# A change to a kernel

A Trainium2 kernel in raw Bass. Each change is traced through the code before it is run; then its result is given, and at the end why.

## The inputs

From the reference program:

~~~python
kernel_name = 'mk_xattn_ffn_d1_seqx_r4_f5fc03'
~~~

The reference program's inputs, by name, type and shape:

~~~text
x: float32 [8, 256, 512]
ctx_2048: float32 [8, 256, 512]
L0_xattn_Wi: float32 [1536, 16]
L0_xattn_bi: float32 [16]
L0_xattn_Wf: float32 [1536, 16]
L0_xattn_bf: float32 [16]
L0_xattn_ln_scale: float32 [512]
L0_ffn_gate_up_packed: int32 [2816, 64]
L0_ffn_gate_up_scales: float16 [4, 2816]
L0_ffn_down_packed: int32 [512, 176]
L0_ffn_down_scales: float16 [11, 512]
~~~

## The kernel

This version passes the check below. Parts that the changes do not touch are left out, as marked.

~~~python
from contextlib import ExitStack
import concourse.bass as bass
from concourse import mybir
F32 = mybir.dt.float32
F16 = mybir.dt.float16
I32 = mybir.dt.int32
ALU = mybir.AluOpType
ACT = mybir.ActivationFunctionType
AX = mybir.AxisListType
P = 128
B, S, E, NH = 8, 256, 512, 16
DH = E // NH
PAIRS = B // 2
TT = 2 * S // P
KT = E // P
HG = P // DH
I = 1408
FT = I // P
GU = 2 * FT
NW = E // 8
DW = I // 8
BLKS = 2
UNITS = 2 * KT
PX = 1024.0
EPS_LN = 1e-5
EPS = 1e-6
FP4_SCALE = 16384.0
SIGN_MASK = 0x80008000 - (1 << 32)
MAGN_MASK = 0x0E000E00
VAR_MAX = 1e38
RSQRT_START = float(0x5F3759DF)
GROWS = DH + NH
SCORES_AT = tuple(2 * u + 1 for u in range(UNITS))
SCORES = {h: u for u, h in enumerate(SCORES_AT)}
EXPS = {h - 2: u for u, h in enumerate(SCORES_AT) if u}
MASKS = {0: 0, **EXPS}
# ... lines 37 to 43 stand in the diff
PARTS = ((0, 1), (2,), (3,))
BEFORE_TURNS, BEFORE_BACK = 5, 5
GU_PREP = {0: range(5), 1: range(5, 7), 2: range(7, 9), 3: range(9, FT)}
DN_PREP = {6: range(4), 7: range(4, 8), 8: range(8, FT)}
DN_WORDS_AT = 2
class Chain:
    def __init__(self, eng, sem):
        self.eng, self.sem, self.per, self.n, self.base = eng, sem, None, 0, 0
    def start(self, p):
        if self.per is None and self.n:
            self.per = self.n
        self.base = 0 if self.per is None else p * self.per
# ... lines 56 to 64 left out
def xattn_ffn(nc, x, ctx, Wi, bi, Wf, bf, ln_scale, gu_packed, gu_scales, dn_packed, dn_scales, out):
# ... lines 66 to 68 left out
    negm_dram = nc.dram_tensor("negm_dram", (2 * NH, S), F32, kind="Internal").ap()
    es = ExitStack()
    with es:
        def sb(name, shape, dt=F32):
            return es.enter_context(nc.sbuf_tensor(name, shape, dt))
        def sem(name):
            return es.enter_context(nc.semaphore(name))
# ... lines 76 to 78 left out
        bias_col = sb("bias_col", [GROWS, 1])
        ln_row = sb("ln_row", [P, E])
        w_gate = sb("w_gate", [P, 3 * KT, GROWS])
        gu_val = sb("gu_val", [P, GU, KT, P], F16)
        w_down = sb("w_down", [P, FT, E])
        gu_scale = sb("gu_scale", [P, KT * GU])
        dn_scale = sb("dn_scale", [P, FT * KT])
        sc_raw = sb("sc_raw", [KT * GU, P], F16)
        dsc_raw = sb("dsc_raw", [FT * KT, P], F16)
        x_sb = sb("x_sb", [P, TT, E])
        x_res = sb("x_res", [P, TT, E])
        ctx_sb = sb("ctx_sb", [P, TT, E])
# ... lines 91 to 99 stand in the diff
        later = sb("later", [P, 2, HG, DH + 1])
        decay = sb("decay", [P, 2, NH])
        yT = sb("yT", [P, 2, KT, TT * P], F16)
        ffn = sb("ffn", [P, 8, TT * P])
        th = sb("th", [P, 2, TT * P])
        hT = sb("hT", [P, FT, TT * P])
        gates = negm[0:NH, 0].rearrange("q h s -> q (h s)").rearrange("q (g s) -> q g s", g=2)
        am = negm[0:NH, 1].rearrange("q h s -> q (h s)").rearrange("q (g s) -> q g s", g=2)
        lf = negm[0:NH, 2:4].rearrange("q u h s -> q (u h s)").rearrange("q (g s) -> q g s", g=4)
        nm = sb("nm", [NH, TT * P])
        aT = sb("aT", [P, 2, 2 * NH])
        floor = sb("floor", [P, 2, 2, NH])
# ... lines 112 to 116 left out
        vmean = sb("vmean", [P, 2, TT * NH])
        hn = sb("hn", [P, 4, TT * NH])
        hr = sb("hr", [P, TT * NH])
# ... lines 120 to 123 left out
            "p (o w) -> p o w", o=GU)
        dn_words = th[:].rearrange("p a b -> p (a b)").bitcast(I32)[:, 0:KT * DW].rearrange(
            "p (o w) -> p o w", o=KT)
        bits = yT[:].rearrange("p a b c -> p (a b c)").bitcast(I32)
        gu_bits = hT[:].rearrange("p a b -> p (a b)").bitcast(I32).rearrange(
            "p (o w i) -> p o w i", o=GU, i=4)
        gu_fp4 = hT[:].rearrange("p a b -> p (a b)").bitcast(F16).rearrange(
            "p (o k) -> p o k", o=GU)
        dn_bits = ffn[:].rearrange("p a b -> p (a b)").bitcast(I32)[:, 0:KT * 4 * DW].rearrange(
            "p (o w i) -> p o w i", o=KT, i=4)
        dn_fp4 = ffn[:].rearrange("p a b -> p (a b)").bitcast(F16)[:, 0:KT * I].rearrange(
            "p (o g w i h) -> p o i g w h", o=KT, g=FT, i=4, h=2)
# ... lines 136 to 142 stand in the diff
        po = es.enter_context(nc.psum_tensor("po", [P, 512], F32))
        pm = pq[:, 2]
        def spare(q, h):
            if isinstance(q, int) and q == PAIRS - 1:
                return h % 2 == 1
            return h == 0 or h % 2 == 1 and h >= SPARE
        def bank(q, h, g):
            if spare(q, h):
                return pq[:, g] if g < 3 else po[:]
            return pf[:, g]
        def bank_y(p, n):
            if isinstance(p, int) and p == 0:
                return pq[:, n % 2]
            return pq[:, 2] if n % 2 == 0 else po[:]
# ... lines 157 to 165 left out
        const_ready = sem("const_ready")
# ... lines 167 to 181 left out
        var1_ready = sem("var1_ready")
        rstd1_ready = sem("rstd1_ready")
        xn_ready = sem("xn_ready")
        vmean_ready = sem("vmean_ready")
        v_ready = sem("v_ready")
        xT_done = sem("xT_done")
        xT_read = sem("xT_read")
        g_done = sem("g_done")
        absf_ready = sem("absf_ready")
        softp_ready = sem("softp_ready")
        nm_ready = sem("nm_ready")
        am_ready = sem("am_ready")
# ... lines 194 to 200 stand in the diff
        state_ready = sem("state_ready")
        later_ready = sem("later_ready")
        o_whole = sem("o_whole")
        exp_done = sem("exp_done")
        mask_done = sem("mask_done")
        prod_done = sem("prod_done")
        pv_done = sem("pv_done")
        o_read = sem("o_read")
        osq_ready = sem("osq_ready")
        oscaled = sem("oscaled")
        hvar_ready = sem("hvar_ready")
        ols_ready = sem("ols_ready")
# ... lines 213 to 220 left out
        t_ready = sem("t_ready")
        tsum_ready = sem("tsum_ready")
        acc_ready = sem("acc_ready")
# ... lines 224 to 235 left out
        def _(sp):
            def load_ctx(p):
                if not (isinstance(p, int) and p == 0):
# ... lines 239 to 244 left out
            def load_xg(p, q):
                if q is not None:
                    sp.wait_ge(acc_ready, 4 * FT * q + 4 * FT)
                elif p > 0:
# ... lines 249 to 260 left out
            def spread_negm(p):
                sp.wait_ge(nm_ready, p + 1)
                take_wait(sp)
                if not (isinstance(p, int) and p == 0):
# ... lines 265 to 277 left out
            def load_units(units):
                for u in units:
                    hg, b = u // 2, u % 2
                    r = b * NH + hg * HG
                    sp.dma_start(negm[:, u % 4].rearrange("q h s -> q (h s)"),
                                 negm_dram[r:r + HG, :].rearrange("h s -> (h s)").partition_broadcast(P)
# ... lines 284 to 311 left out
            for i, w in enumerate((Wi, Wf)):
                sp.dma_start(w_gate[:, :, i * DH:i * DH + NH], w.rearrange("(k q) h -> q k h", q=P)
                             ).then_inc(s_const, 16)
            for i, v in enumerate((bi, bf)):
                sp.dma_start(bias_col[i * DH:i * DH + NH], v.rearrange("(h o) -> h o", o=1)
# ... lines 317 to 326 left out
                iteration(p, p - 1, p + 1)
            iteration(PAIRS - 1, PAIRS - 2, None)
            iteration(None, PAIRS - 1, None)
        @block.gpsimd
        def _(pool):
            def setup():
                pool.memset(ident[:], 0.0).then_inc(const_ready, 1)
                pool.wait_ge(const_ready, 1)
                pool.affine_select(out=ident[:], in_=ident[:], compare_op=ALU.not_equal, fill=1.0, base=0,
                                   pattern=[[-1, P]], channel_multiplier=1).then_inc(const_ready, 1)
                pool.wait_ge(const_ready, 2)
# ... lines 338 to 355 stand in the diff
            def centre_v(p):
                pool.wait_ge(vmean_ready, p + 1)
                pool.wait_ge(s_ctx, 16 * p + 16)
                if not (isinstance(p, int) and p == 0):
                    pool.wait_ge(pv_done, UNITS * p)
                for tt in range(TT):
                    m = vmean[:, 1, tt * NH:(tt + 1) * NH].unsqueeze(2).to_broadcast([P, NH, DH])
                    pool.tensor_tensor(v_sb[:, tt, :, 0:DH],
                                       ctx_sb[:, tt].rearrange("q (h d) -> q h d", d=DH), m, ALU.add
                                       ).then_inc(v_ready, 1)
# ... lines 366 to 383 stand in the diff
                for tt in range(TT):
                    pool.wait_ge(osq_ready, 2 * p + 1 + tt // 2)
                    o = tok[:, tt, :, 0:DH]
                    pool.tensor_tensor(o, o, ln_row[:].rearrange("q (h d) -> q h d", d=DH), ALU.mult
                                       ).then_inc(ols_ready, 1)
                pool.wait_ge(s_x, 16 * p + 16)
                for tt in range(TT):
                    pool.wait_ge(oscaled, TT * p + tt + 1)
                    xt = x_sb[:, tt].rearrange("q (h d) -> q h d", d=DH)
                    pool.tensor_tensor(xt, xt, tok[:, tt, :, 0:DH], ALU.add).then_inc(x1_ready, 1)
            def norm2(p):
                pool.wait_ge(var2_ready, p + 1)
                pool.tensor_tensor(rs[:, 1], vv[:, 1], neghalf[:, 0:TT], ALU.pow).then_inc(rstd2_ready, 1)
            def sum_t(q, h):
                pool.wait_ge(t_ready, 4 * FT * q + 2 * h + 2)
                t = ffn[:, 2 * (h % 2)]
                pool.tensor_tensor(t, t, ffn[:, 2 * (h % 2) + 1], ALU.add).then_inc(tsum_ready, 1)
            def gated(q, j):
                pool.wait_ge(acc_ready, 4 * FT * q + 4 * j + 4)
                pool.wait_ge(gg_ready, FT * q + j + 1)
                pool.tensor_tensor(hT[:, j], ffn[:, 6 + j % 2], th[:, j % 2], ALU.mult
                                   ).then_inc(h_ready, 1)
            def down(q, part):
                pool.wait_ge(ms_ready, 3 * q + part + 1)
                c = slice(PARTS[part][0], PARTS[part][-1] + 1)
# ... lines 409 to 441 left out
            centre_v(0)
            iteration(0, None, 1)
            for p in range(1, PAIRS - 1):
                iteration(p, p - 1, p + 1)
            iteration(PAIRS - 1, PAIRS - 2, None)
            iteration(None, PAIRS - 1, None)
        @block.scalar
        def _(act):
            chain = Chain(act, act_g)
            def read_xT(p, half):
                for m in range(half * KT, half * KT + KT):
# ... lines 453 to 460 stand in the diff
                chain.start(p)
                act.wait_ge(absf_ready, p + 1)
                chain.link(act.activation(lf[:, 1], lf[:, 0], ACT.Exp, scale=-1.0))
                act.activation(lf[:, 2], lf[:, 1], ACT.Ln, bias=1.0).then_inc(softp_ready, 1)
            def floors(p):
                act.wait_ge(aT_ready, p + 1)
                if not (isinstance(p, int) and p == 0):
                    act.wait_ge(hvar_ready, p)
                act.activation(floor[:].rearrange("q b c h -> q c b h"),
                               pm[:, 4 * NH:8 * NH].rearrange("q (c b h) -> q c b h", c=2, b=2),
                               ACT.Exp).then_inc(floor_ready, 1)
                act.activation(decay[:].rearrange("q b h -> q (b h)"), pm[:, 8 * NH:10 * NH], ACT.Exp
                               ).then_inc(floor_ready, 1)
            def exps(p, u):
                hg, b = u // 2, u % 2
                act.wait_ge(s_negm[u % 4], 32 * p + 16 * (u // 4) + 16)
                act.wait_ge(aT_ready, p + 1)
                if u >= 2:
                    act.wait_ge(pv_done, UNITS * p + u - 1)
                elif not (isinstance(p, int) and p == 0):
                    act.wait_ge(hvar_ready, p)
# ... lines 482 to 488 stand in the diff
                hg, b = u // 2, u % 2
                act.wait_ge(pv_done, UNITS * p + u + 1)
                act.activation(tok[:, 2 * b:2 * b + 2, hg * HG:(hg + 1) * HG, :].rearrange(
                                   "q c h d -> q c (h d)"),
                               po[:, 0:2 * HG * (DH + 1)].rearrange("q (c n) -> q c n", c=2),
                               ACT.Copy).then_inc(o_read, 1)
            def squares(p, b):
                act.wait_ge(o_whole, UNITS * p + UNITS - 1 + b)
                act.wait_ge(pv_done, UNITS * p + UNITS - 1 + b)
                g = slice(b * 2 * NH, (b + 1) * 2 * NH)
                act.activation(osq[:, g], tok[:].rearrange("q t h d -> q (t h) d")[:, g, 0:DH], ACT.Square
                               ).then_inc(osq_ready, 1)
            def read_yT(p):
                for n in range(KT):
                    act.wait_ge(yT_done, KT * p + n + 1)
                    if n == 0 and not (isinstance(p, int) and p == 0):
                        act.wait_ge(pu_done, 8 * FT * p)
                    act.activation(yT[:, 0, n], bank_y(p, n), ACT.Copy).then_inc(yh_ready, 1)
            def scale_t(q, h):
                o = h // 2 + h % 2 * FT
                if h >= 2:
                    act.wait_ge(acc_ready, 4 * FT * q + 2 * h - 3)
                for g in range(2):
                    act.wait_ge(pu_done, 8 * FT * q + 4 * h + g + 1)
                    act.activation(ffn[:, 2 * (h % 2) + g], bank(q, h, g), ACT.Copy,
                                   scale=gu_scale[:, g * GU + o:g * GU + o + 1]).then_inc(t_ready, 1)
            def tanh(q, j):
                act.wait_ge(acc_ready, 4 * FT * q + 4 * j + 2)
# ... lines 517 to 547 left out
            def iteration(p, q, n):
                for h in range(GU):
                    if q is not None:
                        scale_t(q, h)
                    elif h % 2 == 0 and h > 0:
# ... lines 553 to 591 left out
            iteration(0, None, 1)
            for p in range(1, PAIRS - 1):
                iteration(p, p - 1, p + 1)
            iteration(PAIRS - 1, PAIRS - 2, None)
            iteration(None, PAIRS - 1, None)
        @block.tensor
        def _(pe):
            def turn_x(p, half):
                first = isinstance(p, int) and p <= 1
                for m in range(half * KT, half * KT + KT):
                    n = TURNS[m]
# ... lines 603 to 609 stand in the diff
                    if m == KT:
                        pe.wait_ge(xn_ready, p + 1)
                    if m >= 2:
                        pe.wait_ge(xT_read, 2 * KT * p + m - 1)
                    for tt in range(TT):
                        c = slice((n % KT) * P, (n % KT + 1) * P)
                        src = xg[:, tt, c] if n < KT else ctx_sb[:, tt, c]
                        last = pe.transpose(pq[:, m % 2, tt * P:(tt + 1) * P], src, ident[:])
                    last.then_inc(xT_done, 1)
            def gate_sums(p):
                pe.wait_ge(xT_read, 2 * KT * (p + 1))
                if isinstance(p, int) and p == 0:
                    pe.wait_ge(wg_ready, 1)
                elif not (isinstance(p, int) and p == 1):
                    pe.wait_ge(yh_ready, KT * p)
                    pe.wait_ge(yl_ready, KT * p)
                for k in range(2 * KT):
                    last = pe.matmul(pm[0:GROWS, :], w_gate[:, k], xT[:, k],
                                     start=(k == 0), stop=(k == 2 * KT - 1))
                last.then_inc(g_done, 1)
            def turn_back(p):
                pe.wait_ge(am_ready, 2 * p + 2)
                take_wait(pe)
                for w in range(2):
                    for c in range(2):
                        for b in range(2):
                            k = (2 * (2 * w + c) + b) * NH
                            last = pe.transpose(pm[:, k:k + NH], am[:, w, b * S + c * P:b * S + (c + 1) * P],
                                                ident[0:NH, 0:NH])
                for b in range(2):
# ... lines 640 to 661 stand in the diff
                    pe.wait_ge(t_ready, 4 * FT * q + 2)
                pe.matmul(pq[:, 1, 0:HG * (DH + 1)], ctx_sb[:, 2 * b, hg * P:(hg + 1) * P],
                          vw[:, u % 2].rearrange("q h d -> q (h d)"), start=True, stop=True
                          ).then_inc(st_done, 1)
            def values(p, q, u):
                hg, b = u // 2, u % 2
                if u == 0 and q is not None:
                    pe.wait_ge(acc_ready, 4 * FT * q + 2)
                if u == 0:
                    pe.wait_ge(v_ready, TT * p + TT)
                if u > 0:
# ... lines 673 to 684 stand in the diff
                          ).then_inc(pv_done, 1)
            def turn_y(p):
                pe.wait_ge(yn_ready, p + 1)
# ... lines 688 to 694 stand in the diff
                    if n >= 2:
                        pe.wait_ge(yh_ready, KT * p + n - 1)
                        pe.wait_ge(yl_ready, KT * p + n - 1)
                    for tt in range(TT):
                        last = pe.transpose(bank_y(p, n)[:, tt * P:(tt + 1) * P],
                                            yn[:, tt, n * P:(n + 1) * P], ident[:])
                    last.then_inc(yT_done, 1)
            def ffn_up(q, h):
                if h == 0:
                    pe.wait_ge(yh_ready, KT * q + KT)
                    pe.wait_ge(yl_ready, KT * q + KT)
                prev = h - 1 if h and spare(q, h - 1) == spare(q, h) else h - 2
                if spare(q, h) and h == 0:
                    pe.wait_ge(xT_read, 2 * KT * (q + 2))
                    pe.wait_ge(floor_ready, 2 * (q + 2))
# ... lines 710 to 716 stand in the diff
                    if spare(q, h) and (prev < 0 or not spare(q, prev)):
                        pass
                    elif prev < 0 or spare(q, prev) != spare(q, h):
                        pe.wait_ge(o_ready, TT * q + g + 1)
                    elif g < 2:
                        pe.wait_ge(t_ready, 4 * FT * q + 2 * prev + 1 + g)
                    else:
                        pe.wait_ge(acc_ready, 4 * FT * q + 2 * prev - 1 + g)
                    for part in range(2):
                        last = pe.matmul(bank(q, h, g), gu_val[:, h // 2 + h % 2 * FT, g], yT[:, part, g],
                                         start=(part == 0), stop=(part == 1))
                    last.then_inc(pu_done, 1)
            def down(q, tt, js):
                if tt == 0 and js[0] == 0:
                    pe.wait_ge(t_ready, 4 * FT * (q + 1) - 2)
                if tt == 2 and js[0] == 0:
                    pe.wait_ge(acc_ready, 4 * FT * (q + 1) - 2)
                for j in js:
                    if tt == 0:
                        pe.wait_ge(h_ready, FT * q + j + 1)
                    last = pe.matmul(pf[:, tt], hT[:, j, tt * P:(tt + 1) * P], w_down[:, j],
                                     start=(j == 0), stop=(j == FT - 1))
                if js[-1] == FT - 1:
                    last.then_inc(dn_done, 1)
            def prepare(j):
                if j == 0:
                    pe.wait_ge(const_ready, 6)
# ... lines 744 to 747 left out
                for n in GU_PREP.get(j, ()):
# ... lines 749 to 753 left out
                    for o in range(2):
                        for g in range(KT):
                            k = (o * KT + g) * P
                            last = pe.transpose(
# ... lines 758 to 760 left out
                    last.then_inc(gut_done, 1)
                for n in DN_PREP.get(j, ()):
# ... lines 763 to 767 left out
                    for o in range(KT):
                        last = pe.transpose(
                            pf[:, n % 4, o * P:(o + 1) * P],
                            dn_f32[:, o, n * P:(n + 1) * P],
                            ident[:])
                    last.then_inc(dnt_done, 1)
            def iteration(p, q, n):
                for h in range(GU):
                    if q is not None:
                        ffn_up(q, h)
                    elif h % 2 == 0 and h > 0:
# ... lines 779 to 792 stand in the diff
                    down(q, 2, range(BEFORE_TURNS))
                if n is not None:
                    turn_x(n, 0)
                if p is not None and q is not None:
                    turn_y(p)
                if n is not None:
                    turn_x(n, 1)
                    gate_sums(n)
                if q is not None:
                    down(q, 2, range(BEFORE_TURNS, FT))
                    down(q, 3, range(BEFORE_BACK))
# ... lines 804 to 809 left out
            pe.wait_ge(const_ready, 6)
# ... lines 811 to 822 left out
        def _(dve):
# ... lines 824 to 835 left out
                    return
                g1.wait()
                dve.tensor_scalar(vv[:, 0], mv[:, 0, :, 1], EPS_LN, None, ALU.add).then_inc(var1_ready, 1)
            def norm1(p):
                dve.wait_ge(rstd1_ready, p + 1)
                for tt in range(TT):
                    last = dve.tensor_scalar(xg[:, tt], xg[:, tt], mv[:, 0, tt, 0:1], rs[:, 0, tt:tt + 1],
                                             ALU.subtract, ALU.mult)
                last.then_inc(xn_ready, 1)
            def v_means(p):
                dve.wait_ge(s_ctx, 16 * p + 16)
# ... lines 847 to 861 stand in the diff
                if isinstance(p, int) and p == 0:
                    dve.wait_ge(s_const, 16 * 7)
                f = slice(DH, DH + NH)
                g2.link(dve.tensor_scalar(gates[:, 1], pm[f, :], bias_col[f], None, ALU.add))
                dve.scalar_tensor_tensor(lf[:, 0], gates[:, 1], -1.0, gates[:, 1], ALU.mult, ALU.max
                                         ).then_inc(absf_ready, 1)
                g2.link(dve.tensor_scalar(gates[:, 0], pm[0:NH, :], bias_col[0:NH], None, ALU.add))
            def scans(p):
                dve.wait_ge(softp_ready, p + 1)
                g2.link(dve.scalar_tensor_tensor(lf[:, 3], gates[:, 1], 0.0, lf[:, 2], ALU.min, ALU.subtract))
                batches = slice(0, S), slice(S, 2 * S)
# ... lines 873 to 882 left out
                if not (isinstance(p, int) and p == 0):
                    dve.wait_ge(s_nm, 16 * p)
                dve.tensor_scalar(nm[:], lf[:, 2], -1.0, None, ALU.mult).then_inc(nm_ready, 1)
                dve.wait_ge(nm_ready, p + 1)
                for b in range(2):
                    c = slice(b * S + P, (b + 1) * S)
                    g2.inc(dve.tensor_scalar(lf[:, 0, c], nm[:, c], nm[:, b * S + P - 1:b * S + P], None,
                                             ALU.subtract))
                g2.wait()
                dve.scalar_tensor_tensor(am[:, 1], lf[:, 2], -1.0, lf[:, 1], ALU.mult, ALU.subtract
                                         ).then_inc(am_ready, 1)
# ... lines 894 to 907 stand in the diff
                dve.tensor_tensor(state[:, u % 2], pq[:, 1, 0:HG * (DH + 1)].rearrange(
                    "q (h d) -> q h d", h=HG), own_rows[:], ALU.mult).then_inc(state_ready, 1)
            def later_part(p, u):
                hg, b = u // 2, u % 2
                dve.wait_ge(pv_done, UNITS * p + u + 1)
                if u == 0:
                    dve.wait_ge(floor_ready, 2 * p + 2)
                dve.tensor_tensor(later[:, u % 2], pq[:, 1, HG * (DH + 1):2 * HG * (DH + 1)].rearrange(
                                      "q (h d) -> q h d", h=HG),
                                  decay[:, b, hg * HG:(hg + 1) * HG].unsqueeze(2).to_broadcast(
                                      [P, HG, DH + 1]), ALU.mult).then_inc(later_ready, 1)
            def add_later(p, u):
                hg, b = u // 2, u % 2
                dve.wait_ge(o_read, UNITS * p + u + 1)
                dve.wait_ge(later_ready, UNITS * p + u + 1)
                o = tok[:, 2 * b + 1, hg * HG:(hg + 1) * HG, :]
                dve.tensor_tensor(o, o, later[:, u % 2], ALU.add).then_inc(o_whole, 1)
            def post(p):
# ... lines 926 to 929 left out
                link(dve.scalar_tensor_tensor(hn[:, 0], sums[:, :, DH], -1.0, sums[:, :, DH],
                                              ALU.mult, ALU.max))
# ... lines 932 to 934 left out
                link(dve.tensor_tensor(hn[:, 2], hn[:, 1], hn[:, 1], ALU.mult))
                dve.wait_ge(osq_ready, 2 * p + 2)
                link(dve.tensor_reduce(hn[:, 0], osq, AX.X, ALU.add))
                link(dve.tensor_scalar(hn[:, 1], hn[:, 0], 1.0 / DH, None, ALU.mult))
                dve.scalar_tensor_tensor(hn[:, 3], hn[:, 2], EPS, hn[:, 1], ALU.mult, ALU.add
# ... lines 940 to 944 left out
                link(dve.tensor_scalar(hr[:].bitcast(I32), hn[:, 0].bitcast(I32), -1.0, RSQRT_START,
                                       ALU.mult, ALU.add))
                for _ in range(3):
                    link(dve.tensor_tensor(hn[:, 0], hr[:], hr[:], ALU.mult))
                    link(dve.scalar_tensor_tensor(hn[:, 1], hn[:, 0], -0.5, hn[:, 3], ALU.mult, ALU.mult))
                    link(dve.scalar_tensor_tensor(hr[:], hn[:, 1], 1.5, hr[:], ALU.add, ALU.mult))
                for tt in range(TT):
                    dve.wait_ge(ols_ready, TT * p + tt + 1)
                    o = tok[:, tt, :, 0:DH]
                    r = hr[:, tt * NH:(tt + 1) * NH].unsqueeze(2).to_broadcast([P, NH, DH])
                    dve.tensor_tensor(o, o, r, ALU.mult).then_inc(oscaled, 1)
# ... lines 956 to 961 left out
            def norm2(p):
                dve.wait_ge(rstd2_ready, p + 1)
                po_steps.link(dve.tensor_scalar(rk[:], rs[:, 1], PX, None, ALU.mult))
                for tt in range(TT):
                    last = dve.tensor_scalar(yn[:, tt].rearrange("q (w i h) -> q w h i", i=4, h=2),
                                             x_sb[:, tt].rearrange("q (w h i) -> q w h i", i=4, h=2),
                                             mv[:, 1, tt, 0:1], rk[:, tt:tt + 1], ALU.subtract, ALU.mult)
                last.then_inc(yn_ready, 1)
# ... lines 970 to 974 left out
            def ffn_up(q, h, p, u):
                j, w = h // 2, h % 2
                o = j + w * FT
                if u is not None:
                    products(p, u, (0,))
# ... lines 980 to 984 left out
                dve.scalar_tensor_tensor(acc, bank(q, h, 2), gu_scale[:, 2 * GU + o:2 * GU + o + 1],
                                         ffn[:, 2 * w], ALU.mult, ALU.add).then_inc(acc_ready, 1)
                dve.wait_ge(pu_done, 8 * FT * q + 4 * h + 4)
                dve.wait_ge(acc_ready, 4 * FT * q + 2 * h + 1)
                dve.scalar_tensor_tensor(acc, bank(q, h, 3), gu_scale[:, 3 * GU + o:3 * GU + o + 1],
                                         acc, ALU.mult, ALU.add).then_inc(acc_ready, 1)
                if u is not None:
                    products(p, u, (1,))
                    keep_state(p, u)
            def gate(q, j):
                dve.wait_ge(th_ready, FT * q + j + 1)
                dve.scalar_tensor_tensor(th[:, j % 2], th[:, j % 2], 1.0, ffn[:, 4 + j % 2],
                                         ALU.add, ALU.mult).then_inc(gg_ready, 1)
            def down(q, part):
                tiles = PARTS[part]
                c = slice(tiles[0], tiles[-1] + 1)
                dve.wait_ge(ss_ready, TT * q + tiles[-1] + 1)
                dve.tensor_scalar(ms[:, c], ssq[:, c], 1.0 / E, EPS, ALU.mult, ALU.add).then_inc(ms_ready, 1)
                dve.wait_ge(yr_ready, 3 * q + part + 1)
                dve.wait_ge(s_res, 16 * q + 16)
                for tt in tiles:
                    dve.scalar_tensor_tensor(x_res[:, tt], pf[:, tt], yr[:, tt:tt + 1], x_res[:, tt],
                                             ALU.mult, ALU.add).then_inc(o_ready, 1)
# ... lines 1008 to 1012 left out
            def decode(words, dst, a, bb, i):
                step(dve.tensor_scalar(a, words, 12 - 4 * i, SIGN_MASK, ALU.logical_shift_left,
                                       ALU.bitwise_and))
                if i < 3:
                    step(dve.tensor_scalar(bb, words, 9 - 4 * i, MAGN_MASK, ALU.logical_shift_left,
                                           ALU.bitwise_and))
                else:
                    step(dve.tensor_scalar(bb, words, 3, MAGN_MASK, ALU.logical_shift_right,
                                           ALU.bitwise_and))
                step(dve.tensor_tensor(dst(i), a, bb, ALU.bitwise_or))
                if i == 3:
# ... lines 1024 to 1030 stand in the diff
                dve.wait_ge(s_words, 32)
                o = slice(j * FT, (j + 1) * FT)
                a, bb = (bits[:, k * FT * NW:(k + 1) * FT * NW].rearrange("q (o w) -> q o w", o=FT)
                         for k in range(2))
                for i in range(4):
                    decode(gu_words[:, o], lambda i: gu_bits[:, o, :, i], a, bb, i)
            def prepare_down(j):
                if j < 4:
                    dve.wait_ge(xT_done, 2 * KT)
                    a, bb = (bits[:, k * KT * DW:(k + 1) * KT * DW].rearrange("q (o w) -> q o w", o=KT)
                             for k in range(2))
                    decode(dn_words, lambda i: dn_bits[:, :, :, i], a, bb, j)
# ... lines 1043 to 1047 left out
                for i in range(4):
                    s = dn_scale[:].rearrange("q (g o) -> q g o", o=KT)[:, :, o]
                    dve.tensor_tensor(
                        dn_f32[:, o].rearrange("q (g w h i) -> q i g w h", g=FT, h=2, i=4)[:, i],
                        dn_fp4[:, o, i], s.unsqueeze(2).unsqueeze(3).to_broadcast([P, FT, 16, 2]),
                        ALU.mult).then_inc(dn32_ready, 1)
            def iteration(p, q, n):
                for h in range(GU):
                    u = SCORES.get(h) if p is not None else None
                    if u is not None and q is None:
                        products(p, u, range(BLKS))
                        keep_state(p, u)
                    if q is not None:
                        if h % 2 == 0 and h > 0:
                            gate(q, h // 2 - 1)
                        ffn_up(q, h, p, u)
                    elif DN_WORDS_AT <= h < DN_WORDS_AT + 8:
                        prepare_down(h - DN_WORDS_AT)
                    if p is not None and h in VALUES:
# ... lines 1067 to 1074 stand in the diff
                        norm1(n)
                if q is None:
                    post(p)
                    v_means(n)
                    norm2_sums(p)
                    gate_rows(n)
                    norm2(p)
# ... lines 1082 to 1089 stand in the diff
                if p is not None:
                    post(p)
                if n is not None:
                    norm1_sums(n)
                if p is not None:
                    norm2_sums(p)
                if n is not None:
                    norm1(n)
                if p is not None:
                    norm2(p)
                    low_yT(p)
                if q is not None:
# ... lines 1102 to 1109 stand in the diff
                    down(q, 1)
                if n is not None:
                    read_a(n)
                if q is not None:
                    down(q, 2)
            norm1_sums(0)
            norm1(0)
            v_means(0)
# ... lines 1118 to 1126 stand in the diff
            dve.sem_inc(o_ready, TT)
            for p in range(1, PAIRS - 1):
                iteration(p, p - 1, p + 1)
            iteration(PAIRS - 1, PAIRS - 2, None)
            iteration(None, PAIRS - 1, None)
_INS = ["x", "ctx_2048", "L0_xattn_Wi", "L0_xattn_bi", "L0_xattn_Wf", "L0_xattn_bf", "L0_xattn_ln_scale",
        "L0_ffn_gate_up_packed", "L0_ffn_gate_up_scales", "L0_ffn_down_packed", "L0_ffn_down_scales"]
def kernel(**inputs):
    import numpy as _np
    import concourse.bacc as _bacc
    from concourse import mybir as _mybir
    from concourse.bass_utils import run_bass_kernel_spmd as _run
# ... lines 1139 to 1144 left out
    args.append(nc.dram_tensor("out_0", (B, S, E), F32, kind="ExternalOutput").ap())
# ... lines 1146 to 1148 left out
~~~

## The check

Each version is built for the chip and then run in the instruction-level simulator with its race detector on. The run must end, and the outputs must be finite and agree with the reference within bounds. A version can fail by a data race, a semaphore race, a deadlock, NaN or inf, wrong values, a read of memory that it has not written, or a refusal by the build. The simulator fills memory that was never written with NaN and refuses most reads of bytes that still belong to an earlier tile.

## Change 1, to the kernel above

~~~diff
--- before.py
+++ after.py
@@ -37,7 +37,6 @@
 VALUES = {h + 1: u for u, h in enumerate(SCORES_AT)}
 READ_O = {h + 2: u for u, h in enumerate(SCORES_AT)}
 ADD = {h + 2: u for u, h in enumerate(SCORES_AT)}
-SPREAD = {SCORES_AT[1] + 3: 2, SCORES_AT[3] + 3: 3}
 SQUARES = {SCORES_AT[-2] + 3: 0, SCORES_AT[-1] + 3: 1}
 SPARE = 19
 TURNS = (*range(KT, 2 * KT), *range(KT))
@@ -91,9 +90,8 @@
         tok = sb("tok", [P, TT, NH, DH + 1])
         xT = sb("xT", [P, 2 * KT, TT * P])
         v_sb = sb("v_sb", [P, TT, NH, DH + 1])
-        q_diag = sb("q_diag", [P, 2, HG, TT * P])
         negm = sb("negm", [P, 4, HG, S])
-        dmat = sb("dmat", [P, 2, BLKS, HG, P])
+        dmat = sb("dmat", [P, 2, 2, BLKS, HG // 2, P])
         vw = sb("vw", [P, 2, HG, DH + 1])
         state = sb("state", [P, 2, HG, DH + 1])
         own_rows = sb("own_rows", [P, HG, DH + 1])
@@ -136,7 +134,7 @@
         dn_f32 = hT[:].rearrange("p a b -> p (a b)").rearrange("p (o k) -> p o k", o=KT)
         xg = ffn[:, 0:TT]
         yn = tok[:].rearrange("p a b c -> p a (b c)")[:, :, 0:E]
-        osq = dmat[:].rearrange("p a b c d -> p (a b c d)")[:, 0:TT * E].rearrange(
+        osq = dmat[:].rearrange("p a r b c d -> p (a r b c d)")[:, 0:TT * E].rearrange(
             "p (g d) -> p g d", d=DH)
         pf = es.enter_context(nc.psum_tensor("pf", [P, 4, 512], F32))
         pq = es.enter_context(nc.psum_tensor("pq", [P, 3, 512], F32))
@@ -194,7 +192,7 @@
         back_done = sem("back_done")
         aT_ready = sem("aT_ready")
         floor_ready = sem("floor_ready")
-        qdiag_ready = sem("qdiag_ready")
+        qk_half = sem("qk_half")
         qk_done = sem("qk_done")
         vw_ready = sem("vw_ready")
         st_done = sem("st_done")
@@ -338,18 +336,17 @@
                 pool.tensor_copy(ident16[:], ident[:]).then_inc(const_ready, 1)
                 pool.memset(neghalf[:], -0.5).then_inc(const_ready, 1)
                 pool.memset(v_sb[:, :, :, DH:DH + 1], 1.0).then_inc(const_ready, 1)
-                pool.memset(q_diag[:], 0.0).then_inc(const_ready, 1)
                 pool.memset(w_gate[:, :, NH:DH], 0.0).then_inc(const_ready, 1)
                 pool.memset(own_rows[:], float(DH) ** -0.5).then_inc(const_ready, 1)
-                pool.wait_ge(const_ready, 8)
+                pool.wait_ge(const_ready, 7)
                 pool.affine_select(out=own_rows[:], in_=own_rows[:], compare_op=ALU.is_ge, fill=0.0, base=0,
                                    pattern=[[-DH, HG], [0, DH + 1]], channel_multiplier=1
                                    ).then_inc(const_ready, 1)
-                pool.wait_ge(const_ready, 9)
+                pool.wait_ge(const_ready, 8)
                 pool.affine_select(out=own_rows[:], in_=own_rows[:], compare_op=ALU.is_ge, fill=0.0,
                                    base=DH - 1, pattern=[[DH, HG], [0, DH + 1]], channel_multiplier=-1
                                    ).then_inc(const_ready, 1)
-                pool.wait_ge(const_ready, 10)
+                pool.wait_ge(const_ready, 9)
             def rstd1(p):
                 pool.wait_ge(var1_ready, p + 1)
                 pool.tensor_tensor(rs[:, 0], vv[:, 0], neghalf[:, 0:TT], ALU.pow).then_inc(rstd1_ready, 1)
@@ -366,18 +363,20 @@
             def mask(p, u):
                 pool.wait_ge(exp_done, UNITS * p + u + 1)
                 take_wait(pool)
-                for blk in range(BLKS):
-                    d = dmat[:, u % 2, blk]
+                for half in range(2):
+                    d = dmat[:, u % 2, half].rearrange("q k h s -> q (k h) s")
                     pool.affine_select(out=d, in_=d, compare_op=ALU.is_ge, fill=0.0, base=0,
                                        pattern=[[0, HG], [1, P]], channel_multiplier=-1
                                        ).then_inc(mask_done, 1)
                 hg, b = u // 2, u % 2
                 if u == 0:
                     pool.wait_ge(v_ready, TT * p + TT)
-                pool.wait_ge(mask_done, 2 * UNITS * p + 2 * u + 1)
-                pool.tensor_tensor(vw[:, u % 2], v_sb[:, 2 * b, hg * HG:(hg + 1) * HG, :],
-                                   dmat[:, u % 2, 0, :, P - 1:P].to_broadcast([P, HG, DH + 1]), ALU.mult
-                                   ).then_inc(vw_ready, 1)
+                for half in range(2):
+                    pool.wait_ge(mask_done, 2 * UNITS * p + 2 * u + 1 + half)
+                    pool.tensor_tensor(vw[:, u % 2, 2 * half:2 * half + 2],
+                                       v_sb[:, 2 * b, hg * HG + 2 * half:hg * HG + 2 * half + 2, :],
+                                       dmat[:, u % 2, half, 0, :, P - 1:P].to_broadcast([P, 2, DH + 1]), ALU.mult
+                                       ).then_inc(vw_ready, 1)
             def post(p):
                 if isinstance(p, int) and p == 0:
                     pool.wait_ge(s_const, 16 * 7)
@@ -453,8 +452,7 @@
                     n = TURNS[m]
                     act.wait_ge(xT_done, 2 * KT * p + m + 1)
                     if m == 0 and not (isinstance(p, int) and p == 0):
-                        act.wait_ge(qdiag_ready, NH * p)
-                        act.wait_ge(qk_done, BLKS * UNITS * p)
+                        act.wait_ge(qk_done, UNITS * p)
                         act.wait_ge(pv_done, UNITS * p)
                     act.activation(xT[:, n], pq[:, m % 2], ACT.Copy).then_inc(xT_read, 1)
             def softplus(p):
@@ -482,7 +480,7 @@
                 for h in range(HG):
                     bh = b * NH + hg * HG + h
                     for c in range(BLKS):
-                        last = act.activation(dmat[:, u % 2, c, h], negm[:, u % 4, h, c * P:(c + 1) * P],
+                        last = act.activation(dmat[:, u % 2, h // 2, c, h % 2], negm[:, u % 4, h, c * P:(c + 1) * P],
                                               ACT.Exp, bias=aT[:, c, bh:bh + 1])
                 last.then_inc(exp_done, 1)
             def read_o(p, u):
@@ -603,7 +601,7 @@
                     if m == 0:
                         pe.wait_ge(s_ctx, 16 * p + 16)
                         if not (isinstance(p, int) and p == 0):
-                            pe.wait_ge(prod_done, BLKS * UNITS * p)
+                            pe.wait_ge(prod_done, 2 * UNITS * p)
                             pe.wait_ge(later_ready, UNITS * p)
                         if not first:
                             pe.wait_ge(t_ready, 4 * FT * (p - 1))
@@ -640,22 +638,30 @@
                     last = pe.transpose(pm[:, (8 + b) * NH:(9 + b) * NH], lf[:, 0, b * S + P:(b + 1) * S],
                                         ident[0:NH, 0:NH])
                 last.then_inc(back_done, 1)
-            def scores(p, q, u):
+            def scores(p, q, u, hh):
                 hg, b = u // 2, u % 2
-                pe.wait_ge(qdiag_ready, NH * p + HG * (hg + 1))
-                if u == 0:
+                if u == 0 and hh == 0:
                     pe.wait_ge(floor_ready, 2 * p + 2)
+                if hh == 0:
+                    pe.wait_ge(xT_read, 2 * KT * p + KT + hg + 1)
+                    if u > 0:
+                        pe.wait_ge(prod_done, 2 * UNITS * p + 2 * u)
+                    elif q is not None:
+                        pe.wait_ge(t_ready, 4 * FT * q + 1)
+                        pe.wait_ge(acc_ready, 4 * FT * q + 1)
+                else:
+                    pe.wait_ge(qk_half, UNITS * p + u + 1)
                 for blk in range(BLKS):
-                    if u > 0:
-                        pe.wait_ge(prod_done, BLKS * UNITS * p + BLKS * (u - 1) + blk + 1)
-                    elif q is not None:
-                        pe.wait_ge(*((t_ready, 4 * FT * q + 1), (acc_ready, 4 * FT * q + 1))[blk])
                     t0 = b * S + blk * P
-                    pe.matmul(pq[:, 2 * blk], xT[:, KT + hg, t0:t0 + P],
-                              q_diag[:, hg % 2, :, t0:t0 + P], start=True, stop=True).then_inc(qk_done, 1)
+                    for half in range(2):
+                        r = slice((2 * half + hh) * DH, (2 * half + hh + 1) * DH)
+                        c = (blk * 2 + hh) * P
+                        last = pe.matmul(pq[:, 2 * half, c:c + P], xT[r, KT + hg, t0:t0 + P],
+                                         xT[r, hg, t0:t0 + P], start=True, stop=True)
+                last.then_inc(qk_done if hh else qk_half, 1)
             def state_sums(p, q, u):
                 hg, b = u // 2, u % 2
-                pe.wait_ge(vw_ready, UNITS * p + u + 1)
+                pe.wait_ge(vw_ready, 2 * UNITS * p + 2 * u + 2)
                 if u > 0:
                     pe.wait_ge(later_ready, UNITS * p + u)
                 elif q is not None:
@@ -673,12 +679,14 @@
                     pe.wait_ge(o_read, UNITS * p + u)
                 elif not (isinstance(p, int) and p == 0):
                     pe.wait_ge(o_read, UNITS * p)
-                for s in range(2):
-                    pe.wait_ge(prod_done, BLKS * UNITS * p + BLKS * u + 1 + s)
-                    for h in range(HG):
-                        pe.matmul(po[:, (s * HG + h) * (DH + 1):(s * HG + h + 1) * (DH + 1)],
-                                  dmat[:, u % 2, s, h], v_sb[:, 2 * b + s, hg * HG + h],
-                                  start=True, stop=True)
+                for half in range(2):
+                    pe.wait_ge(prod_done, 2 * UNITS * p + 2 * u + 1 + half)
+                    for s in range(BLKS):
+                        for hh in range(2):
+                            h = 2 * half + hh
+                            pe.matmul(po[:, (s * HG + h) * (DH + 1):(s * HG + h + 1) * (DH + 1)],
+                                      dmat[:, u % 2, half, s, hh], v_sb[:, 2 * b + s, hg * HG + h],
+                                      start=True, stop=True)
                 pe.wait_ge(state_ready, UNITS * p + u + 1)
                 pe.matmul(pq[:, 1, HG * (DH + 1):2 * HG * (DH + 1)], xT[:, hg, b * S + P:(b + 1) * S],
                           state[:, u % 2].rearrange("q h d -> q (h d)"), start=True, stop=True
@@ -688,7 +696,7 @@
                 if isinstance(p, int) and p == 0:
                     pe.wait_ge(xT_read, 2 * KT * 2)
                 else:
-                    pe.wait_ge(prod_done, BLKS * UNITS * (p + 1))
+                    pe.wait_ge(prod_done, 2 * UNITS * (p + 1))
                     pe.wait_ge(o_read, UNITS * (p + 1))
                     pe.wait_ge(acc_ready, 4 * FT * p)
                 for n in range(KT):
@@ -710,7 +718,7 @@
                     pe.wait_ge(o_read, UNITS * (q + 1))
                 elif spare(q, h) and (prev < 0 or not spare(q, prev)):
                     pairs = PAIRS if isinstance(q, int) and q == PAIRS - 1 else q + 2
-                    pe.wait_ge(prod_done, BLKS * UNITS * pairs)
+                    pe.wait_ge(prod_done, 2 * UNITS * pairs)
                     pe.wait_ge(later_ready, UNITS * pairs)
                     pe.wait_ge(o_read, UNITS * pairs)
                 for g in range(KT):
@@ -779,14 +787,16 @@
                         prepare(h // 2)
                     if p is not None:
                         if q is None and h in VALUES and VALUES[h] + 1 < UNITS:
-                            scores(p, q, VALUES[h] + 1)
+                            scores(p, q, VALUES[h] + 1, 0)
                         if h in VALUES:
                             values(p, q, VALUES[h])
                             if q is None and VALUES[h] + 1 < UNITS:
+                                scores(p, q, VALUES[h] + 1, 1)
                                 state_sums(p, q, VALUES[h] + 1)
                         if h in SCORES and (q is not None or SCORES[h] == 0):
-                            scores(p, q, SCORES[h])
+                            scores(p, q, SCORES[h], 0)
                             state_sums(p, q, SCORES[h])
+                            scores(p, q, SCORES[h], 1)
                 if q is not None:
                     down(q, 0, range(FT))
                     down(q, 1, range(FT))
@@ -847,15 +857,6 @@
                 g1.link(dve.tensor_reduce(vmean[:, 0], ctx_sb[:].rearrange("q t (h d) -> q (t h) d", d=DH),
                                        AX.X, ALU.add))
                 dve.tensor_scalar(vmean[:, 1], vmean[:, 0], -1.0 / DH, None, ALU.mult).then_inc(vmean_ready, 1)
-            def spread_q(p, hg):
-                dve.wait_ge(xT_read, 2 * KT * p + KT + hg + 1)
-                if isinstance(p, int) and p == 0 and hg == 0:
-                    dve.wait_ge(const_ready, 10)
-                if hg >= 2:
-                    dve.wait_ge(qk_done, BLKS * (UNITS * p + 2 * (hg - 1)))
-                for h in range(HG):
-                    r = slice(h * DH, (h + 1) * DH)
-                    dve.tensor_copy(q_diag[r, hg % 2, h], xT[r, hg]).then_inc(qdiag_ready, 1)
             def gate_rows(p):
                 g2.start(p)
                 dve.wait_ge(g_done, p + 1)
@@ -894,14 +895,14 @@
             def read_a(p):
                 dve.wait_ge(back_done, p + 1)
                 dve.tensor_copy(aT[:].rearrange("q c n -> q (c n)"), pm[:, 0:4 * NH]).then_inc(aT_ready, 1)
-            def products(p, u, blks):
-                for blk in blks:
-                    if blk == 0:
+            def products(p, u, halves):
+                for half in halves:
+                    if half == 0:
                         dve.wait_ge(mask_done, 2 * UNITS * p + 2 * u + 2)
-                        dve.wait_ge(vw_ready, UNITS * p + u + 1)
-                    dve.wait_ge(qk_done, BLKS * UNITS * p + BLKS * u + blk + 1)
-                    d = dmat[:, u % 2, blk].rearrange("q h s -> q (h s)")
-                    dve.scalar_tensor_tensor(d, pq[:, 2 * blk], float(DH) ** -0.5, d, ALU.mult, ALU.mult
+                        dve.wait_ge(vw_ready, 2 * UNITS * p + 2 * u + 2)
+                        dve.wait_ge(qk_done, UNITS * p + u + 1)
+                    d = dmat[:, u % 2, half].rearrange("q k h s -> q (k h s)")
+                    dve.scalar_tensor_tensor(d, pq[:, 2 * half], float(DH) ** -0.5, d, ALU.mult, ALU.mult
                                              ).then_inc(prod_done, 1)
             def keep_state(p, u):
                 dve.wait_ge(st_done, UNITS * p + u + 1)
@@ -1024,7 +1025,7 @@
                     dve.sem_inc(fp4_ready, 1)
             def gate_weights():
                 dve.wait_ge(s_const, 16 * 7)
-                dve.wait_ge(const_ready, 10)
+                dve.wait_ge(const_ready, 9)
                 dve.tensor_tensor(w_gate[:, KT:2 * KT], w_gate[:, KT:2 * KT], w_gate[:, 2 * KT:3 * KT],
                                   ALU.add).then_inc(wg_ready, 1)
             def prepare_up(j):
@@ -1067,8 +1068,6 @@
                         later_part(p, VALUES[h])
                     if p is not None and h in ADD:
                         add_later(p, ADD[h])
-                    if p is not None and h in SPREAD:
-                        spread_q(p, SPREAD[h])
                     if q is None and 11 <= h < 11 + TT:
                         norm1_sums(n, (h - 11,))
                     if q is None and h == 11 + TT:
@@ -1082,8 +1081,6 @@
                     scans(n)
                     low_yT(p)
                     read_a(n)
-                    spread_q(n, 0)
-                    spread_q(n, 1)
                     return
                 if q is not None:
                     gate(q, FT - 1)
@@ -1102,8 +1099,6 @@
                     down(q, 0)
                 if n is not None:
                     v_means(n)
-                    spread_q(n, 0)
-                    spread_q(n, 1)
                     gate_rows(n)
                     scans(n)
                 if q is not None:
@@ -1118,9 +1113,7 @@
             gate_weights()
             prepare_up(0)
             gate_rows(0)
-            spread_q(0, 0)
             scans(0)
-            spread_q(0, 1)
             read_a(0)
             prepare_up(1)
             iteration(0, None, 1)
~~~

### Trace

1. Hunks in order.
- `SPREAD` goes.
- `q_diag` goes; `dmat` becomes [P, 2, 2, BLKS, 2, P], still 2048 floats a partition; `osq` flattens the new shape.
- `qdiag_ready` is replaced by `qk_half`.
- Pool setup: one memset fewer; `const_ready` waits 8, 9, 10 become 7, 8, 9.
- Pool `mask`: selects per half; two `vw` products, two `vw_ready` increments a unit.
- ScalarE `read_xT`: `qdiag_ready` wait dropped, `qk_done` count `UNITS * p`.
- `exps`: new `dmat` index.
- `turn_x`, `turn_y`, `ffn_up`: `BLKS` written as 2.
- `scores(p, q, u, hh)`: 32-row matmuls from `xT` into `pq[:, 0]` and `pq[:, 2]`; `state_sums` waits for the doubled `vw_ready`.
- `values`: loops by half.
- TensorE `iteration`: `scores` split in two calls.
- VectorE: `spread_q` and its calls go; `products` by half; `gate_weights` waits for 9.

2. `const_ready`. Increments: ident memset 1, select 2, `ident16` 3, `neghalf` 4, `v_sb` 5, `w_gate` 6, `own_rows` 7, selects 8 and 9. The new waits 7, 8, 9 match. Two TensorE waits stay unchanged: `pe.wait_ge(const_ready, 6)` in `prepare` and in TensorE's start. Could 6 be met by different increments? Before, increment 6 was the `q_diag` memset; now it is the `w_gate` memset, still from Pool alone, and `ident`, `ident16` lie below it. Lines 56 to 64, 744 to 747 and 811 to 822 are left out, so other users of this count cannot be listed.

3. Waits lost with `spread_q`: `xT_read` (taken over by `scores`, hh 0), `qk_done` (guarded `q_diag` only), and `const_ready` 10 on VectorE. `keep_state` reads `own_rows`; `gate_weights()` runs earlier on VectorE and waits for 9, the last `own_rows` select. That read stays ordered.

4. Shapes in `scores`. DH = 32, HG = 4. `r` starts at (2·half + hh)·32: hh 0 gives partitions 0 and 64, hh 1 gives 32 and 96. Both operands use the same `r`, K = 32, M = 128, N = 128, SBUF fp32, output fp32 PSUM from partition 0. The Trainium skill, "TensorE: Matmul & The Clock Gate", states that the row tile follows the operands' start partition at 0, 32, 64 or 96, so all four are legal for the chip. Columns c = (2·blk + hh)·128: 0 and 256 for hh 0, 128 and 384 for hh 1, ending at 512, inside one bank.

5. Row tiles sharing a bank. The Trainium skill, "PSUM — Partial Sum Buffer", warns that writes from different row tiles into one bank at once collide. Within one call, bank 0 gets only row tile hh·32 and bank 2 only row tile 64 + hh·32. Across calls bank 0 gets tile 0 then tile 32. Is the second ordered after the first completes? `pe.wait_ge(qk_half, UNITS * p + u + 1)` precedes hh 1; the increment sits on the last matmul of hh 0, and the TensorE page states that matmuls complete in program order. For p 0, u 0: wait 1, first increment. For p 3, u 7: wait 32, the 32nd. Next unit's hh 0 follows the previous hh 1 through `prod_done` ≥ 16p + 2u, which needs `qk_done` ≥ 8p + u. The collision is shut out in both directions.

6. Full-array writes to the same banks. `ffn_up` uses `pq[:, g]` when `spare`. At h 0 it precedes `scores` u 0 at h 1, which waits for `t_ready` 4·FT·q + 1 (bank 0 read) and `acc_ready` 4·FT·q + 1 (bank 2 read). Both now come before any write, as hh 0 touches both banks. At h ≥ 19 `ffn_up` waits for `prod_done` of all units. `floor_ready` 2p + 2 covers ScalarE's read of `pm`; `read_a` precedes it through `aT_ready`. `xT_read` ≥ 8p + 5 + hg leaves the last turn into bank 0 (m 6) to `gate_sums`, which waited for 8(p + 1), and to `floor_ready`.

7. Written bits. Each matmul has `start=True, stop=True`; clearing the bank's bits leaves data in place and nothing accumulates. After both calls all 512 columns of each bank are written before `products` reads them, behind `qk_done` ≥ 8p + u + 1.

8. Layout. Bank `2·half` holds (blk, hh, s); `dmat[:, u % 2, half]` flattens as (k, h, s), the same order. `exps` writes head h at half h // 2, slot h % 2; `scores` uses rows of head 2·half + hh; `values` reads `dmat[:, u % 2, half, s, hh]` against `v_sb` head 2·half + hh. The product over 32 rows equals the old 128-row product against the zero-padded `q_diag`. The mask pattern [[0, 4], [1, 128]] fits the view (k h) = 4 by 128, and both blocks took the same mask before. `vw` reads block 0, column 127, shape [P, 2, 1], broadcast to [P, 2, 33], matching two heads of `v_sb`.

9. Counts. `mask_done` 2 a unit: u 0 waits 1 then 2; u 7, p 3 waits 63, 64. `vw_ready` 2 a unit: `products` and `state_sums` wait 16p + 2u + 2, covering both Pool reads before the in-place product. `prod_done` 2 a unit, half 0 first; `values` waits 2u + 1 + half. `products(p, u, (1,))` has no wait of its own but follows the half 0 waits on VectorE. `read_xT` of pair p waits for `qk_done` 8p before overwriting `xT`, the total after p pairs. Reuse of `vw` and `dmat` slots passes through `exps` waiting for `pv_done` u − 1 from u 2 on, and for `hvar_ready` p at u 0 and 1 of the later pairs.

10. Deadlock, first iteration (q None). TensorE: h 1: scores(0,0), state_sums(0), scores(0,1). h 2: scores(1,0) needs `prod_done` 2, which needs `qk_done` 1 (given), mask and `vw` of unit 0. values(0) needs `state_ready` 1, from `keep_state(0)` after `st_done` 1. scores(1,1), then state_sums(1) needs `later_ready` 1, from VectorE at h 2 after `pv_done` 1. VectorE's products(1) at h 3 comes later. h 16: after prepare(8), values(7) and no scores or state_sums. No cycle; eight increments each of `qk_half` and `qk_done`.

11. Deadlock, later iterations. h 3: state_sums(1) now stands before `qk_done`. It needs `later_ready` (VectorE h 2, after values(0)) and `vw_ready` for unit 1, hence `exps(1)`, issued at h 1 on ScalarE, ahead of products(1). At h 1 state_sums(0) needs `t_ready` 4·FT·q + 2 from `scale_t(q, 0)`, independent of `qk_done`. VectorE's `acc_ready` at h waits behind products(u, half 0), but TensorE's `ffn_up(h + 1)` comes after scores(u, 1). Part of Pool's and ScalarE's iteration bodies is left out. The printed waits form no cycle.

12. Bank 1. In the `SCORES` branch `state_sums` writes `pq[:, 1]` between the two score calls; it is a different bank from 0 and 2, and its own waits are unchanged apart from `vw_ready`.

13. No fault follows from the printed lines. The riskiest new access is the hh 1 write from row tiles 32 and 96 into banks just written by tiles 0 and 64, closed by `pe.wait_ge(qk_half, UNITS * p + u + 1)`. The remaining doubt is how the build treats fp32 operands starting at partition 96. The version is expected to pass.

Verdict before the run: it passes the check (chance of passing: 72 in 100).

### Result

The version passed the check. It also gave the right result on a Trainium2 chip.

## Why change 1 passed

A near version failed with a data race:

~~~text
PsumBankConflict: PSUM bank conflict (core 0): PE WRITE(pq) and the earlier PE WRITE(pq) both use PSUM bank 4, partitions 0-31, and nothing orders them: the earlier instruction is PE instruction #95 and engine PE is only synchronized with PE instructions through #92. PSUM collision: two Tensor Engine matmuls from different row tiles (stationary operands at SBUF partitions 0 and 32, tiling mode 32x128) write the same PSUM bank quadrant (partitions 0-127 and 0-127) without ordering. The PE array runs different row tiles of one tiling mode concurrently; on trn2 this is NRT error 1004 (PSUM_COLLISION) at 4 or more fp32 columns per matmul and silently wrong sums at 1-2 columns.
[cut]
~~~

From that version to this one:

~~~diff
--- before.py
+++ after.py
@@ -193,4 +193,5 @@
         aT_ready = sem("aT_ready")
         floor_ready = sem("floor_ready")
+        qk_half = sem("qk_half")
         qk_done = sem("qk_done")
         vw_ready = sem("vw_ready")
@@ -649,4 +650,6 @@
                         pe.wait_ge(t_ready, 4 * FT * q + 1)
                         pe.wait_ge(acc_ready, 4 * FT * q + 1)
+                else:
+                    pe.wait_ge(qk_half, UNITS * p + u + 1)
                 for blk in range(BLKS):
                     t0 = b * S + blk * P
@@ -656,6 +659,5 @@
                         last = pe.matmul(pq[:, 2 * half, c:c + P], xT[r, KT + hg, t0:t0 + P],
                                          xT[r, hg, t0:t0 + P], start=True, stop=True)
-                if hh == 1:
-                    last.then_inc(qk_done, 1)
+                last.then_inc(qk_done if hh else qk_half, 1)
             def state_sums(p, q, u):
                 hg, b = u // 2, u % 2
~~~

The new `scores` replaces one 128-row matmul against `q_diag` with 32-row matmuls whose operands start at `r = slice((2 * half + hh) * DH, ...)`. Bank `pq[:, 0]` is therefore written from partitions 0 (hh 0) and 32 (hh 1), and `pq[:, 2]` from 64 and 96.

The deciding rule stands in the Trainium skill, "PSUM — Partial Sum Buffer", and the message agrees: matmuls from different row tiles must not write one bank at once, and queue order does not separate them.

The near version had no wait between the two calls that covers the hh 0 matmuls. Its message names two PE writes of `pq`, with "stationary operands at SBUF partitions 0 and 32, tiling mode 32x128". These are the half 0 matmuls of `scores` with hh 0 and hh 1: in the printed code no other write of `pq` has a stationary operand that starts at partition 32. The earlier is #95, while PE was synchronized only through #92.

The passing version closes this with `last.then_inc(qk_done if hh else qk_half, 1)` and `pe.wait_ge(qk_half, UNITS * p + u + 1)`. The increment sits on the last of the four hh 0 matmuls, and matmuls complete in program order. The opposite direction, hh 1 to the next unit's hh 0 within a pair, is held by `pe.wait_ge(prod_done, 2 * UNITS * p + 2 * u)`, since `products` first waits for `qk_done`.

The trace in hindsight. The forecast was right. Step 5 decided it: it put row tiles 0 and 32 in one bank and closed the pair with the `qk_half` wait, the line the near version lacked. Its counts hold: wait 1 at p 0, u 0, and 32 at p 3, u 7.

Steps 2 and 11 rested partly on left-out lines, as they said. Step 11 placed `exps(1)` at h 1 from `EXPS`, with ScalarE's call site not printed. The result settles step 13's doubt: the build took fp32 operands at partition 96, and the chip run gave the right result. No deadlock arose in either iteration form.

To carry over. When a change splits a 128-row matmul into matmuls on 32-partition slices, list for each PSUM bank the start partitions of the operands that write it. Wherever two of one tiling mode differ and write the same bank quadrant, check that a wait that covers the earlier matmul's completion, or an explicit drain, stands between them, both within a unit and across to the next unit.
